# A change to a kernel

A Trainium2 kernel in raw Bass for eight cores. Each change is traced through the code before it is run; then its result is given, and at the end why.

## The inputs

From the reference program:

~~~python
kernel_name = 'mk_sandwich_d1_jaxref_1024_8283ee'
def setup_inputs(seed: int = 0):
    np.random.seed(seed)
    _w = jnp.asarray
    def _L0_attn_setup():
        import jax, jax.numpy as jnp
        import numpy as np
        D_MODEL = 1024
        N_HEADS = 16
        HEAD_DIM = 64
        WINDOW = 512
        ROPE_BASE = 10000.0
        def _rope_tables(L, hd, dtype):
            inv_freq = 1.0 / ROPE_BASE ** (jnp.arange(0, hd, 2, dtype=jnp.float32) / hd)
            freqs = jnp.arange(L, dtype=jnp.float32)[:, None] * inv_freq[None, :]
            cos = jnp.repeat(jnp.cos(freqs), 2, axis=-1).astype(dtype)
            sin = jnp.repeat(jnp.sin(freqs), 2, axis=-1).astype(dtype)
            return (cos, sin)
        def _rotate_half(x):
            x1 = x[..., ::2]
            x2 = x[..., 1::2]
            return jnp.stack((-x2, x1), axis=-1).reshape(x.shape)
        key = jax.random.key(seed)
        k1, k2, k3 = jax.random.split(key, 3)
        x = jax.random.normal(k1, (1, 4096, D_MODEL), jnp.float32)
        w_qkv = jax.random.normal(k2, (D_MODEL, 3 * D_MODEL), jnp.float32) * 0.02
        w_out = jax.random.normal(k3, (D_MODEL, D_MODEL), jnp.float32) * 0.02
        return {'x': x, 'w_qkv': w_qkv, 'w_out': w_out}
    _L0_attn_in = _L0_attn_setup()
    def _L0_ffn_setup():
        import jax, jax.numpy as jnp
        import numpy as np
        DIM = 1024
        def _reference_tuple_inner(x, W_r, W_k, W_v, mu_r, mu_k):
            B, T, C = x.shape
            x_prev = jnp.concatenate([jnp.zeros((B, 1, C), x.dtype), x[:, :-1, :]], axis=1)
            xr = mu_r * x + (1.0 - mu_r) * x_prev
            xk = mu_k * x + (1.0 - mu_k) * x_prev
            r = jax.nn.sigmoid(jnp.einsum('btc,dc->btd', xr, W_r))
            k = jnp.einsum('btc,dc->btd', xk, W_k)
            k_act = jnp.square(jax.nn.relu(k))
            out = r * jnp.einsum('btc,dc->btd', k_act, W_v)
            new_state = x[:, -1, :]
            return (out, new_state)
        key = jax.random.key(seed)
        ks = jax.random.split(key, 6)
        B, T, C = (8, 2048, DIM)
        x = jax.random.normal(ks[0], (B, T, C), dtype=jnp.float32)
        s = 1.0 / np.sqrt(C)
        W_r = jax.random.uniform(ks[1], (C, C), jnp.float32, -s, s)
        W_k = jax.random.uniform(ks[2], (C, C), jnp.float32, -s, s)
        W_v = jax.random.uniform(ks[3], (C, C), jnp.float32, -s, s)
        mu_r = jax.random.uniform(ks[4], (C,), jnp.float32)
        mu_k = jax.random.uniform(ks[5], (C,), jnp.float32)
        return {'x': x, 'W_r': W_r, 'W_k': W_k, 'W_v': W_v, 'mu_r': mu_r, 'mu_k': mu_k}
    _L0_ffn_in = _L0_ffn_setup()
    _d = {
        "L0_attn_x": _L0_attn_in["x"],
        "L0_attn_w_qkv": _L0_attn_in["w_qkv"],
        "L0_attn_w_out": _L0_attn_in["w_out"],
        "L0_ffn_W_r": _L0_ffn_in["W_r"],
        "L0_ffn_W_k": _L0_ffn_in["W_k"],
        "L0_ffn_W_v": _L0_ffn_in["W_v"],
        "L0_ffn_mu_r": _L0_ffn_in["mu_r"],
        "L0_ffn_mu_k": _L0_ffn_in["mu_k"],
    }
    _x0 = _d["L0_attn_x"]
    _d["L0_attn_x"] = jax.random.normal(jax.random.fold_in(jax.random.key(seed), 1), (4, 4096, 1024), dtype=_x0.dtype)
    del _x0
    return _d
~~~

## The kernel

This version passes the check below. Parts that the changes do not touch are left out, as marked.

~~~python
import numpy as np
import ml_dtypes
import concourse.bass as bass
import concourse.mybir as mybir
from concourse.bass_utils import run_bass_kernel_spmd
from contextlib import ExitStack
F32 = mybir.dt.float32
BF16 = mybir.dt.bfloat16
AF = mybir.ActivationFunctionType
ALU = mybir.AluOpType
AX = mybir.AxisListType
bfloat16 = ml_dtypes.bfloat16
D = 1024
NH = 16
HD = 64
EXT = 2560
NT = 20
QT0 = 3
NQ = NT - QT0
OUT_T = 2048
MASKV = -1e30
EPS = 1e-5
R = 6
XR = 5
RV = 6
PR = 4
TS = 16
SEMS = (
    "setup", "masks", "mask0", "mask1", "consts_on", "pzero", "wk", "wv", "wq", "wo", "wfk", "wfr", "wfv",
    "x0", "x1", "x2r", "x3", "x4", "tab0", "tab1", "tab2", "tab3", "spA", "spB",
    "mv1", "rstd1", "xln", "mm", "free0", "free1", "free2", "free3", "free6", "free7", "nat",
    "sc", "mx", "ex", "pt0", "pt1", "pt2", "pt3", "av", "oev",
    "mv2", "rstd2", "nb2", "t1n", "x2",
    "ld0", "ld1", "ld2", "res0", "res1", "res2", "res3", "res4", "res5", "mv3", "rstd3", "xl2", "mix", "relu", "sig", "mv4", "rstd4", "nb4", "t2", "ob", "store0", "store1", "store2", "store3", "store4", "store5",
)
MM_SLOT = {"x": -2, "k0": 1, "k1": 2, "q0": 3, "kt": 6, "q1": 6, "v0": 8, "qt": 9, "v1": 10, "ot": 40,
           "w0": 44, "w1": 47}
STEP_SLOT = {"xload": -23, "tabload": -20, "stats1": -9, "rstd1": -7, "norm1": -6, "stats2a": 45,
             "stats2b": 48, "rstd2": 48, "nb2": 50, "apply2": 51, "add2": 53, "spill": 53}
HEAD_SLOT = {
    0: {"xload": -30, "tabload": -30, "stats1": -14, "rstd1": -12, "norm1": -12, "x": -10,
        "k0": 34, "k1": 35, "kt": 38, "v0": 54, "v1": 61},
    1: {"xload": -29, "tabload": -25, "stats1": -13, "rstd1": -10, "norm1": -10, "x": -8,
        "k0": 37, "k1": 38, "kt": 39, "v0": 62, "v1": 63},
    2: {"xload": -28, "tabload": -24, "stats1": -8, "rstd1": -8, "norm1": -8, "x": -4,
        "k0": 39, "k1": 40, "kt": 42, "v0": 64, "v1": 66},
    3: {"xload": -27, "tabload": -20, "stats1": -7, "rstd1": -5, "norm1": -4, "x": 1,
        "k0": 42, "k1": 46, "kt": 49, "q0": 48, "q1": 49, "qt": 50, "v0": 67, "v1": 68},
}
S_OFF = 12
EX_LAG = 2
PT_LAG = 0
AV_LAG = 8
OEV_LAG = 9
F_OFF = 328
UNITS = ([("fk", i) for i in range(8)] +
         [("fr", 0), ("fr", 1), ("fr", 2), ("fr", 3), ("fv", 0), ("fv", 1), ("fr", 4), ("fr", 5),
          ("fv", 2), ("fv", 3), ("fr", 6), ("fr", 7), ("fv", 4), ("fv", 5), ("fv", 6), ("fv", 7)])
EARLY_SLOT = {"stats3": 54, "rstd3": 56, "norm3": 57, "tx": 59}
MASK_OFF = -8
PREP = 21
ITEM_STEP = 1
ITEM_SLOT = {"ld": -8, "stats3": -2, "rstd3": -1, "norm3": 0, "tx": 3}
MIX0 = 313
MIX0_STEP = 1
MIX_LEAD = 11
OUT_LAG = {"ff": 2, "rstd4": 2, "nb4": 3, "t2": 3, "ob": 6, "store": 14, "res": -5}
WF_SLOT = {"wfk": 303, "wfr": 323, "wfv": 318}
FULL_SLOT = 332
N_FIRST = -30
def slot_table():
    table = {}
    for t in range(NT):
        steps = {} if t < QT0 else {w: TS * t + off for w, off in {**MM_SLOT, **STEP_SLOT}.items()}
        steps.update(HEAD_SLOT.get(t, {}))
        for what, n in steps.items():
            table[(what, n)] = t
    for t in range(4, 8):
        table[("mask", TS * t + MASK_OFF)] = t
    for i in range(5):
        for what, off in EARLY_SLOT.items():
            table[(what, TS * (QT0 + i) + off)] = i
    for i in range(5, 17):
        sup, o = divmod(i - 1, 4)
        for what, off in ITEM_SLOT.items():
            table[(what, F_OFF + 24 * sup - PREP + ITEM_STEP * o + off)] = i
    for c in range(8):
        table[("mix", MIX0 + MIX0_STEP * c)] = c
        for sup in range(1, 4):
            table[("mix", F_OFF + 24 * sup - MIX_LEAD + c)] = 8 * sup + c
    for sup in range(4):
        for i, (kind, j) in enumerate(UNITS):
            n = F_OFF + 24 * sup + i
            table[(kind, n)] = 8 * sup + j
            if kind == "fv":
                table[("ff", n + OUT_LAG["ff"])] = 8 * sup + j
                if j % 2 == 1:
                    for what in ("rstd4", "nb4", "t2", "ob", "store", "res"):
                        table[(what, n + OUT_LAG[what])] = 4 * sup + j // 2
    for what, n in WF_SLOT.items():
        table[(what, n)] = 0
    return table
AT = slot_table()
N_LAST = max(max(n for what, n in AT), TS * (NT - 1) + S_OFF + 15 + max(AV_LAG, OEV_LAG)) + 1
def tile_at(n, what):
    return AT.get((what, n))
def mm_units():
    table, uses, count = {}, {}, 0
    for n in range(N_FIRST, N_LAST):
        for kind in list(MM_SLOT) + ["tx", "fk", "fr", "fv"]:
            t = tile_at(n, kind)
            if t is not None:
                if n < FULL_SLOT:
                    bank = 6 + count % 2
                else:
                    bank = (6, 7, 0, 1, 2, 3)[count % 6]
                table[(kind, t)] = (len(table), bank, uses.get(bank, 0))
                uses[bank] = uses.get(bank, 0) + 1
                count += 1
    return table
MMI = mm_units()
def mm_no(kind, t):
    return MMI[(kind, t)][0] + 1
def pair_no(t, p):
    return (t - QT0) * 8 + p
def head_at(n, lag):
    t, h = divmod(n - lag - S_OFF, TS)
    return (t, h) if QT0 <= t < NT else None
def head_no(t, h):
    return (t - QT0) * 16 + h
def group_no(t, g):
    return (t - QT0) * 4 + g
def rope_no(t, i):
    if t < QT0:
        return 2 * t + i
    return 6 + 4 * (t - QT0) + i
def build_nc():
    nc = bass.Bass("TRN2", target_bir_lowering=False)
    d_x = nc.dram_tensor("x_ext", [EXT, D], F32, kind="ExternalInput").ap()
    d_wqkv = nc.dram_tensor("wqkv", [D, 3 * D], F32, kind="ExternalInput").ap()
    d_wout = nc.dram_tensor("wout", [D, D], F32, kind="ExternalInput").ap()
    d_wr = nc.dram_tensor("wr", [D, D], F32, kind="ExternalInput").ap()
    d_wk = nc.dram_tensor("wk", [D, D], F32, kind="ExternalInput").ap()
    d_wv = nc.dram_tensor("wv", [D, D], F32, kind="ExternalInput").ap()
    d_tabs = nc.dram_tensor("tabs", [128, EXT], F32, kind="ExternalInput").ap()
    d_mus = nc.dram_tensor("mus", [128, 16], F32, kind="ExternalInput").ap()
    d_consts = nc.dram_tensor("consts", [128, 8], F32, kind="ExternalInput").ap()
    d_ident = nc.dram_tensor("ident", [128, 128], BF16, kind="ExternalInput").ap()
    d_mq = nc.dram_tensor("mq", [128, 5 * 640], BF16, kind="ExternalInput").ap()
    d_out = nc.dram_tensor("out", [OUT_T, D], F32, kind="ExternalOutput").ap()
    d_spill = nc.dram_tensor("x2spill", [NQ * 128, D], F32, kind="Internal").ap()
    es = ExitStack()
    S = {n: es.enter_context(nc.semaphore(n)) for n in SEMS}
    nums = sorted(h.num for h in S.values())
    rng = range(nums[0], nums[-1] + 1)
    assert len(nums) == len(rng)
    nc.all_engine_barrier()
    nc.gpsimd.dma_reset(rng)
    nc.gpsimd.sem_clear(rng)
    nc.all_engine_barrier()
    with es:
        consts = es.enter_context(nc.sbuf_tensor("sb_consts", [128, 8], F32))
        mus = es.enter_context(nc.sbuf_tensor("sb_mus", [128, 16], F32))
        ident = es.enter_context(nc.sbuf_tensor("sb_ident", [128, 128], BF16))
        wbig = es.enter_context(nc.sbuf_tensor("wbig", [128, 24 * 1024], BF16))
        CE = consts[:, 2:3]
        CH = consts[:, 3:4]
        def wslice(base, c, lo, n):
            return wbig[:, base * 8192 + c * 1024 + lo:base * 8192 + c * 1024 + lo + n]
        with ExitStack() as p1:
            def sb(name, shape, dt):
                return p1.enter_context(nc.sbuf_tensor(name, shape, dt))
# ... lines 173 to 180 left out
            kqnat = sb("kqnat", [128, 2048], BF16)
            x2T = sb("x2T", [128, 2 * 8 * 520], BF16)
            xr0 = sb("xr0", [128, 4096], BF16)
            xl2a = sb("xl2a", [128, 1024], BF16)
            sneg = sb("sneg", [128, 2 * 1280], F32)
            Pn = sb("Pn", [128, PR * 1280], BF16)
            PT = sb("PT", [128, PR * 1280], BF16)
            onat = sb("onat", [128, 1024], BF16)
            oTs = sb("oTs", [128, 1024], BF16)
            t1 = sb("t1", [128, 1024], F32)
            mqs = sb("mqs", [128, 3 * 640], BF16)
            nm = sb("nm", [128, 32], F32)
            rs = sb("rs", [128, 32], F32)
            rl = sb("rl", [128, 8], F32)
            st1 = sb("st1", [128, 32], F32)
            st2 = sb("st2", [128, 32], F32)
            st3 = sb("st3", [128, 32], F32)
            st4 = sb("st4", [128, 32], F32)
            PS = p1.enter_context(nc.psum_tensor("PS", [128, 4096], F32))
            PSf = PS.ap()
            PSb = PS.ap().bitcast(BF16)
            t1h = t1.ap().bitcast(BF16)
            xln = xll[:, 0:2048]
            xlt = xll[:, 2048:4096]
            tmpA = tmpAB[:, 0:1024]
            tmpB = tmpAB[:, 1024:2048]
            knat = kqnat[:, 0:1024]
            qnat = kqnat[:, 1024:2048]
            dch = xl2a
            qE = qEO[:, 0:2048]
            qO = qEO[:, 2048:4096]
            kaT = xll
            xk_half = (xb.ap().bitcast(BF16)[:, 0:4096], Pn[:, 0:4096])
            xr_half = (xr0[:, 0:4096], PT[:, 0:4096])
            ffb = sneg[:, 0:2048]
            kTf = kT.ap().bitcast(F32)
            rb = qEO.ap().bitcast(F32)
            vf = v_nat.ap().bitcast(F32)
            def mm_col(kind, t):
                return MMI[(kind, t)][1] * 512
            def empty_sem(kind, t):
                return S["free%d" % MMI[(kind, t)][1]]
            def empty_cnt(kind, t):
                return MMI[(kind, t)][2] + 1
            def wait_bank(pe, kind, t):
                bank, uses = MMI[(kind, t)][1:]
                if uses > 0:
                    pe.wait_ge(S["free%d" % bank], uses)
                elif bank < 4:
                    pe.wait_ge(S["mx"], NQ * 16)
            def xsem(t):
                return S[("x0", "x1", "x2r", "x3", "x4")[t % XR]]
            def ptsem(pr):
                return S["pt%d" % (pr % PR)]
            def tabsem(t):
                return S["tab%d" % (t % 4)]
            def spsem(t):
                return S["spA"] if t % 2 == 0 else S["spB"]
            def odd_even_cnt(t, first):
                return 16 * ((t - first) // 2 + 1)
            def x_tile(t):
                return xb[:, (t % XR) * 1024:(t % XR) * 1024 + 1024]
            def xlt_part(t, lo, n):
                if t < 2:
                    return t1h[:, t * 1024 + lo:t * 1024 + lo + n]
                if t < 4:
                    return (onat if t == 2 else oTs)[:, lo:lo + n]
                return xlt[:, (t % 2) * 1024 + lo:(t % 2) * 1024 + lo + n]
            def stat(tab, t, k, n):
                return tab[:, (t % 2) * 16 + k:(t % 2) * 16 + k + n]
            def s_pieces(t, base):
                pieces = []
                for kb in range(5):
                    if t == QT0 and kb == 0:
                        continue
                    col = base + kb * 128
                    slot = (t - 4 + kb) % R
                    if pieces:
                        kb0, col0, n0 = pieces[-1]
                        if col0 // 512 == col // 512 and (t - 4 + kb0) % R + n0 == slot:
                            pieces[-1] = (kb0, col0, n0 + 1)
                            continue
                    pieces.append((kb, col, 1))
                return pieces
            def x2_tile(i):
                if i < 5:
                    return x_tile(i + QT0)
                j = (i - 5) % 3
                return xb[:, 2048:3072] if j == 2 else tmpAB[:, j * 1024:(j + 1) * 1024]
            def xl2_part(i, lo, n):
                if i < 5:
                    return xl2a[:, lo:lo + n]
                return kqnat[:, (i % 2) * 1024 + lo:(i % 2) * 1024 + lo + n]
            def res_tile(g):
                return (kTf if g % 6 < 3 else vf)[:, (g % 3) * 1024:(g % 3) * 1024 + 1024]
            def stat2(tab, i, k, n):
                return tab[:, (i % 2) * 16 + k:(i % 2) * 16 + k + n]
            def spilled(eng, i):
                eng.wait_ge(spsem(i + QT0), odd_even_cnt(i + QT0, QT0))
            def sync_program(sync):
                for dst, src in ((consts, d_consts), (ident, d_ident), (mus, d_mus)):
                    sync.dma_start(out=dst[:], in_=src).then_inc(S["setup"], 16)
                for n in range(N_FIRST, N_LAST):
                    at = head_at(n, PT_LAG)
                    if at is not None and at[1] % 2 == 1:
                        pr = pair_no(at[0], at[1] // 2)
                        sync.wait_ge(S["ex"], 2 * pr + 2)
                        if pr >= PR:
                            sync.wait_ge(S["av"], pr - PR + 1)
                        b = (pr % PR) * 1280
                        sync.dma_start_transpose(out=bass.AP(PT, b, [[PR * 1280, 128], [128, 10], [1, 128]]),
                                                 in_=Pn[:, b:b + 1280]).then_inc(ptsem(pr), 16)
                    t = tile_at(n, "xload")
                    if t is not None:
                        if t >= XR:
                            if t - XR < QT0:
                                sync.wait_ge(S["xln"], t - XR + 1)
                            else:
                                sync.wait_ge(spsem(t - XR), odd_even_cnt(t - XR, QT0))
                            if 0 <= t - XR - QT0 < 5:
                                sync.wait_ge(S["xl2"], t - XR - QT0 + 1)
                        sync.dma_start(out=x_tile(t), in_=d_x[t * 128:(t + 1) * 128, :]).then_inc(xsem(t), 16)
                    if n == 44:
                        sync.wait_ge(S["wk"], 64)
                        sync.dma_start(out=mqs[:, 0:640], in_=d_mq[:, 2560:3200]).then_inc(S["masks"], 16)
                    t = tile_at(n, "mask")
                    if t is not None:
                        if t >= 6:
                            sync.wait_ge(S["mx"], head_no(t - 2, 15) + 1)
                        sync.dma_start(out=mqs[:, 640 * (1 + t % 2):640 * (2 + t % 2)],
                                       in_=d_mq[:, (t - 4) * 640:(t - 3) * 640]).then_inc(S["mask%d" % (t % 2)], 16)
                    t = tile_at(n, "tabload")
                    if t is not None:
                        if t >= 4:
                            done = "k1" if t - 4 < QT0 else "q1"
                            sync.wait_ge(empty_sem(done, t - 4), empty_cnt(done, t - 4))
                        sync.dma_start(out=tabs[:, (t % 4) * 128:(t % 4) * 128 + 128],
                                       in_=d_tabs[:, t * 128:(t + 1) * 128]).then_inc(tabsem(t), 16)
                    t = tile_at(n, "spill")
                    if t is not None:
                        sync.wait_ge(S["x2"], t - QT0 + 1)
                        sync.dma_start(out=d_spill[(t - 3) * 128:(t - 2) * 128, :], in_=x_tile(t)).then_inc(spsem(t), 16)
                    i = tile_at(n, "ld")
                    if i is not None:
                        spilled(sync, i)
                        if i < 7:
                            sync.wait_ge(S["nat"], rope_no(NT - 1, 3) + 1)
                        elif i == 7:
                            spilled(sync, 17 - QT0)
                        else:
                            sync.wait_ge(S["xl2"], i - 2)
                        sync.dma_start(out=x2_tile(i), in_=d_spill[i * 128:(i + 1) * 128, :]).then_inc(
                            S["ld%d" % ((i - 5) % 3)], 16)
                    g = tile_at(n, "res")
                    if g is not None:
                        spilled(sync, g + 1)
                        if g < 3:
                            sync.wait_ge(S["mx"], NQ * 16)
                        elif g < 6:
                            sync.wait_ge(S["av"], NQ * 8)
                        else:
                            sync.wait_ge(S["store%d" % (g % 6)], 16 * (g // 6))
                        sync.dma_start(out=res_tile(g), in_=d_spill[(g + 1) * 128:(g + 2) * 128, :]).then_inc(
                            S["res%d" % (g % 6)], 16)
                    g = tile_at(n, "store")
                    if g is not None:
                        sync.wait_ge(S["ob"], g + 1)
                        sync.dma_start(out=d_out[g * 128:(g + 1) * 128, :], in_=res_tile(g)).then_inc(
                            S["store%d" % (g % 6)], 16)
                for g in range(10, 16):
                    sync.wait_ge(S["store%d" % (g % 6)], 16 * (g // 6 + 1))
            def transposes(pe, kind, t, src, base):
                col = 2 * mm_col(kind, t)
                for c in range(8):
                    last = pe.transpose(PSb[:, col + c * 128:col + (c + 1) * 128],
                                        src[:, base + c * 128:base + (c + 1) * 128], ident[:])
                last.then_inc(S["mm"], 1)
            def product(pe, kind, t, base, lo):
                col = mm_col(kind, t)
                for c in range(8):
                    last = pe.matmul(PSf[:, col:col + 512], xlt_part(t, c * 128, 128),
                                     wslice(base, c, lo, 512), start=(c == 0), stop=(c == 7))
                last.then_inc(S["mm"], 1)
            def scores(pe, t, h):
                no = head_no(t, h)
                if h == 0:
                    pe.wait_ge(empty_sem("kt", t), empty_cnt("kt", t))
                    pe.wait_ge(empty_sem("qt", t), empty_cnt("qt", t))
                if no >= 2:
                    pe.wait_ge(S["mx"], no - 1)
                p, odd = divmod(h, 2)
                qq = qO if odd else qE
                qc = (t % 2) * 1024 + p * 128
                for kb, col, nb in s_pieces(t, odd * 1024):
                    kc = (p * R + (t - 4 + kb) % R) * 128
                    last = pe.matmul(PSf[:, col:col + nb * 128], qq[:, qc:qc + 128],
                                     kT[:, kc:kc + nb * 128], start=True, stop=True)
                last.then_inc(S["sc"], 1)
            def weighted(pe, t, p):
                pr = pair_no(t, p)
                g = p // 2
                first_kb = 1 if t == QT0 else 0
                pe.wait_ge(ptsem(pr), 16 * (pr // PR + 1))
                if p == 0:
                    pe.wait_ge(empty_sem("v1", t), empty_cnt("v1", t))
                if p % 2 == 0 and group_no(t, g) >= 2:
                    pe.wait_ge(S["oev"], group_no(t, g) - 1)
                for odd in range(2):
                    h = 2 * p + odd
                    col = 2048 + (g % 2) * 512 + (h % 4) * 64
                    for kb in range(first_kb, 5):
                        pc = (pr % PR) * 1280 + (odd * 5 + kb) * 128
                        vc = ((t - 4 + kb) % RV) * 1024 + h * 64
                        last = pe.matmul(PSf[:, col:col + 64], PT[:, pc:pc + 128], v_nat[:, vc:vc + 64],
                                         start=(kb == first_kb), stop=(kb == 4))
                last.then_inc(S["av"], 1)
            def tensor_program(pe):
                pe.wait_ge(S["setup"], 48)
                for n in range(N_FIRST, N_LAST):
                    t = tile_at(n, "x")
                    if t is not None:
                        wait_bank(pe, "x", t)
                        pe.wait_ge(S["xln"], t + 1)
                        transposes(pe, "x", t, xln, (t % 2) * 1024)
                    t = tile_at(n, "k0")
                    if t is not None:
                        if t == 0:
                            pe.wait_ge(S["wk"], 64)
                        wait_bank(pe, "k0", t)
                        pe.wait_ge(empty_sem("x", t), empty_cnt("x", t))
                        product(pe, "k0", t, 1, 0)
                    t = tile_at(n, "k1")
                    if t is not None:
                        wait_bank(pe, "k1", t)
                        product(pe, "k1", t, 1, 512)
                    t = tile_at(n, "q0")
                    if t is not None:
                        if t == QT0:
                            pe.wait_ge(S["wq"], 64)
                        wait_bank(pe, "q0", t)
                        product(pe, "q0", t, 0, 0)
                    t = tile_at(n, "kt")
                    if t is not None:
                        wait_bank(pe, "kt", t)
                        pe.wait_ge(S["nat"], rope_no(t, 1) + 1)
                        transposes(pe, "kt", t, knat, 0)
                    t = tile_at(n, "q1")
                    if t is not None:
                        wait_bank(pe, "q1", t)
                        product(pe, "q1", t, 0, 512)
                    t = tile_at(n, "v0")
                    if t is not None:
                        if t == 0:
                            pe.wait_ge(S["wv"], 64)
# ... lines 435 to 437 left out
                    if t is not None:
                        if t == QT0:
                            pe.wait_ge(S["consts_on"], 1)
                        wait_bank(pe, "qt", t)
                        pe.wait_ge(S["nat"], rope_no(t, 3) + 1)
                        transposes(pe, "qt", t, qnat, 0)
                    t = tile_at(n, "v1")
# ... lines 445 to 448 left out
                    if t is not None:
                        wait_bank(pe, "ot", t)
                        pe.wait_ge(S["oev"], group_no(t, 3) + 1)
                        transposes(pe, "ot", t, onat, 0)
                    for h, kind in enumerate(("w0", "w1")):
# ... lines 454 to 468 left out
                    at = head_at(n, AV_LAG)
                    if at is not None and at[1] % 2 == 1:
                        weighted(pe, at[0], at[1] // 2)
                    i = tile_at(n, "tx")
                    if i is not None:
                        wait_bank(pe, "tx", i)
                        pe.wait_ge(S["xl2"], i + 1)
                        col = 2 * mm_col("tx", i)
                        for c in range(8):
                            last = pe.transpose(PSb[:, col + c * 128:col + (c + 1) * 128], xl2_part(i, c * 128, 128),
                                                ident[:])
                        last.then_inc(S["mm"], 1)
                    u = tile_at(n, "fk")
                    if u is not None:
                        sup, j = divmod(u, 8)
                        if u == 0:
                            pe.wait_ge(S["wfk"], 64)
                        if j == 0:
                            pe.wait_ge(S["mix"], sup + 1)
                        wait_bank(pe, "fk", u)
                        col = mm_col("fk", u)
                        for c in range(8):
                            last = pe.matmul(PSf[:, col:col + 512], wslice(1, c, j * 128, 128),
                                             xk_half[sup % 2][:, c * 512:c * 512 + 512], start=(c == 0), stop=(c == 7))
                        last.then_inc(S["mm"], 1)
                    u = tile_at(n, "fr")
                    if u is not None:
                        sup, j = divmod(u, 8)
                        o, h = divmod(j, 2)
                        if u == 0:
                            pe.wait_ge(S["wfr"], 64)
                        wait_bank(pe, "fr", u)
                        col = mm_col("fr", u)
                        for c in range(8):
                            last = pe.matmul(PSf[:, col:col + 512],
                                             xr_half[sup % 2][:, c * 512 + o * 128:c * 512 + o * 128 + 128],
                                             wslice(0, c, h * 512, 512), start=(c == 0), stop=(c == 7))
                        last.then_inc(S["mm"], 1)
                    u = tile_at(n, "fv")
                    if u is not None:
                        sup, j = divmod(u, 8)
# ... lines 510 to 512 left out
                        if j == 0:
                            pe.wait_ge(empty_sem("fk", sup * 8 + 7), empty_cnt("fk", sup * 8 + 7))
                        wait_bank(pe, "fv", u)
                        col = mm_col("fv", u)
                        for c in range(8):
                            last = pe.matmul(PSf[:, col:col + 512], kaT[:, c * 512 + o * 128:c * 512 + o * 128 + 128],
                                             wslice(2, c, h * 512, 512), start=(c == 0), stop=(c == 7))
                        last.then_inc(S["mm"], 1)
            def rope(ve, kind, t, i):
                no = rope_no(t, i)
                base = mm_col(kind, t)
                toff = (no % 2) * 512
                tb = (t % 4) * 128
                if no >= 2:
                    ve.wait_ge(S["nat"], no - 1)
                ve.wait_ge(S["mm"], mm_no(kind, t))
                ve.tensor_tensor(bass.AP(tmpAB, toff, [[2048, 128], [64, 8], [32, 2], [1, 32]]),
# ... lines 530 to 535 left out
            def row_max(ve, t, h):
                no = head_no(t, h)
                lo = 128 if t == QT0 else 0
                mcol = (1 + t % 2 if 4 <= t <= 7 else 0) * 640
                ve.wait_ge(S["sc"], no + 1)
                if no == 0:
                    ve.wait_ge(S["masks"], 16)
                if 4 <= t <= 7 and h == 0:
                    ve.wait_ge(S["mask%d" % (t % 2)], 16 * (t // 2 - 1))
                if no >= 4:
                    ve.wait_ge(S["ex"], no - 3)
                col = (h % 2) * 1024
                dst = (no % 4) * 640
                ve.tensor_tensor_reduce(out=sneg[:, dst + lo:dst + 640], in0=PSf[:, col + lo:col + 640],
                                        in1=mqs[:, mcol + lo:mcol + 640], scale=-0.125, scalar=3e38,
                                        op0=ALU.add, op1=ALU.min,
                                        accum_out=nm[:, (t % 2) * 16 + h:(t % 2) * 16 + h + 1]).then_inc(S["mx"], 1)
            def stats3(ve, i):
                if i < 5:
                    ve.wait_ge(S["x2"], i + 1)
                else:
                    ve.wait_ge(S["ld%d" % ((i - 5) % 3)], 16 * ((i - 5) // 3 + 1))
                ve.bn_stats(stat2(st3, i, 0, 6), x2_tile(i)[:, 0:512])
                ve.bn_stats(stat2(st3, i, 6, 6), x2_tile(i)[:, 512:1024])
                ve.drain()
                ve.bn_aggr(stat2(st3, i, 12, 2), stat2(st3, i, 0, 12)).then_inc(S["mv3"], 1)
            def norm3(ve, i):
                ve.wait_ge(S["rstd3"], i + 1)
                if 1 <= i < 5:
                    ve.wait_ge(S["mm"], mm_no("tx", i - 1))
                elif i >= 7:
                    ve.wait_ge(S["mm"], mm_no("tx", i - 2))
                elif i >= 5:
                    ve.wait_ge(S["mm"], mm_no("qt", NT - 1))
                ve.tensor_scalar(xl2_part(i, 0, 1024), x2_tile(i), stat2(st3, i, 12, 1),
                                 stat2(st3, i, 14, 1), ALU.subtract, ALU.mult).then_inc(S["xl2"], 1)
            def mix_chunk(ve, u):
                sup, c = divmod(u, 8)
                cur = (sup % 2) * 4160
                if c == 0:
                    ve.wait_ge(empty_sem("tx", 4 + 4 * sup), empty_cnt("tx", 4 + 4 * sup))
                    if sup == 0:
                        spilled(ve, 15 - QT0)
# ... lines 579 to 588 left out
                    if sup >= 2:
                        ve.wait_ge(S["mm"], mm_no("fr", (sup - 2) * 8 + 7))
                d = dch[:, (c % 2) * 512:(c % 2) * 512 + 512]
                x = bass.AP(x2T, cur + c * 520 + 8, [[8320, 128], [1, 512]])
# ... lines 593 to 601 left out
            def ff_out(ve, u):
                g, h = divmod(u, 2)
                col = mm_col("fv", u)
                ve.wait_ge(S["mm"], mm_no("fv", u))
                ve.wait_ge(S["sig"], u + 1)
                if u == 0:
                    ve.wait_ge(S["ex"], NQ * 16)
                if h == 0 and g >= 2:
                    ve.wait_ge(S["ob"], g - 1)
                fo = (g % 2) * 1024 + h * 512
                ve.tensor_tensor(ffb[:, fo:fo + 512], PSf[:, col:col + 512],
                                 rb[:, (u % 4) * 512:(u % 4) * 512 + 512], ALU.mult).then_inc(empty_sem("fv", u), 1)
                ve.drain()
                ve.bn_stats(stat2(st4, g, 6 * h, 6), ffb[:, fo:fo + 512])
# ... lines 616 to 618 left out
            def vector_program(ve):
                for n in range(N_FIRST, N_LAST):
# ... lines 621 to 626 left out
                    at = head_at(n, OEV_LAG)
                    if at is not None and at[1] % 4 == 3:
                        t, h = at
                        g = h // 4
# ... lines 631 to 647 left out
                    if t is not None:
# ... lines 649 to 651 left out
                        ve.drain()
                        ve.bn_aggr(stat(st1, t, 12, 2), stat(st1, t, 0, 12)).then_inc(S["mv1"], 1)
                    t = tile_at(n, "norm1")
                    if t is not None:
                        ve.wait_ge(S["rstd1"], t + 1)
                        if t >= 2:
                            ve.wait_ge(S["mm"], mm_no("x", t - 2))
                        ve.tensor_scalar(xln[:, (t % 2) * 1024:(t % 2) * 1024 + 1024], x_tile(t), stat(st1, t, 12, 1),
                                         stat(st1, t, 14, 1), ALU.subtract, ALU.mult).then_inc(S["xln"], 1)
                    t = tile_at(n, "stats2a")
                    if t is not None:
# ... lines 663 to 692 left out
            def rstd_of(sc, tab, t, done):
                sc.activation(stat(tab, t, 14, 1), stat(tab, t, 13, 1), AF.Ln, bias=CE, scale=1.0)
                sc.drain()
                sc.activation(stat(tab, t, 14, 1), stat(tab, t, 14, 1), AF.Exp, bias=0.0, scale=CH).then_inc(S[done], 1)
            def exps(sc, t, h):
                no = head_no(t, h)
                pr = no // 2
                lo = 128 if t == QT0 else 0
                sc.wait_ge(S["mx"], no + 1)
                if no == 0:
                    sc.wait_ge(S["pzero"], 1)
                if h % 2 == 0 and pr >= PR:
                    sc.wait_ge(ptsem(pr), 16 * (pr // PR))
                if h == 0 and t >= QT0 + 2:
                    sc.wait_ge(S["oev"], group_no(t - 2, 3) + 1)
                src = (no % 4) * 640
                dst = (pr % PR) * 1280 + (h % 2) * 640
                hc = (t % 2) * 16 + h
                sc.activation(Pn[:, dst + lo:dst + 640], sneg[:, src + lo:src + 640], AF.Exp,
                              bias=nm[:, hc:hc + 1], scale=-1.0, accum_out=rs[:, hc:hc + 1]).then_inc(S["ex"], 1)
            def x2T_out(sc, i):
                col = 2 * mm_col("tx", i)
                sc.wait_ge(S["mm"], mm_no("tx", i))
                src = PSb[:, col:col + 1024].rearrange("p (c f) -> p c f", c=8)
                if i == 0:
                    dst = bass.AP(x2T, 7, [[8320, 128], [520, 8], [1, 1]])
                    src = src[:, :, 127:128]
                else:
                    sup, o = divmod(i - 1, 4)
                    if sup >= 2 and o == 0:
                        sc.wait_ge(S["mix"], sup - 1)
                    dst = bass.AP(x2T, (sup % 2) * 4160 + 8 + o * 128, [[8320, 128], [520, 8], [1, 128]])
                sc.activation(dst, src, AF.Copy).then_inc(empty_sem("tx", i), 1)
            def kact_out(sc, u):
                sup, j = divmod(u, 8)
                col = mm_col("fk", u)
                sc.wait_ge(S["mm"], mm_no("fk", u))
                sc.activation(PSf[:, col:col + 512], PSf[:, col:col + 512], AF.Relu).then_inc(S["relu"], 1)
                sc.wait_ge(S["relu"], u + 1)
                if sup > 0 and j == 0:
                    sc.wait_ge(S["mm"], mm_no("fv", sup * 8 - 1))
                sc.activation(kaT[:, j * 512:(j + 1) * 512], PSf[:, col:col + 512],
                              AF.Square).then_inc(empty_sem("fk", u), 1)
            def sig_out(sc, u):
                col = mm_col("fr", u)
                r = rb[:, (u % 4) * 512:(u % 4) * 512 + 512]
                sc.wait_ge(S["mm"], mm_no("fr", u))
                if u == 0:
                    sc.wait_ge(S["mx"], NQ * 16)
                if u >= 4:
                    sc.wait_ge(empty_sem("fv", u - 4), empty_cnt("fv", u - 4))
                sc.activation(r, PSf[:, col:col + 512], AF.Exp, bias=0.0, scale=-1.0).then_inc(empty_sem("fr", u), 1)
                sc.drain()
                sc.activation(r, r, AF.Ln, bias=1.0, scale=1.0)
                sc.drain()
                sc.activation(r, r, AF.Exp, bias=0.0, scale=-1.0).then_inc(S["sig"], 1)
            def scalar_program(sc):
                sc.wait_ge(S["setup"], 48)
                for n in range(N_FIRST, N_LAST):
# ... lines 752 to 767 left out
                    for h, kind in enumerate(("v0", "v1")):
                        t = tile_at(n, kind)
                        if t is not None:
                            col = mm_col(kind, t)
                            vc = (t % RV) * 1024 + h * 512
                            sc.wait_ge(S["mm"], mm_no(kind, t))
                            if h == 0 and t - RV >= QT0 - 4 and t >= RV and t - RV + 4 >= QT0:
                                sc.wait_ge(S["av"], pair_no(min(t - RV + 4, NT - 1), 7) + 1)
                            sc.activation(v_nat[:, vc:vc + 512], PSf[:, col:col + 512],
# ... lines 777 to 790 left out
                    for h, kind in enumerate(("w0", "w1")):
                        t = tile_at(n, kind)
                        if t is not None:
                            col = mm_col(kind, t)
                            sc.wait_ge(S["mm"], mm_no(kind, t))
                            if t > QT0 and h == 0:
                                sc.wait_ge(S["x2"], t - QT0)
                            sc.activation(t1[:, h * 512:h * 512 + 512], PSf[:, col:col + 512],
                                          AF.Copy).then_inc(empty_sem(kind, t), 1)
                    u = tile_at(n, "fk")
                    if u is not None:
                        kact_out(sc, u)
                    u = tile_at(n, "fr")
                    if u is not None:
                        sig_out(sc, u)
                    i = tile_at(n, "tx")
                    if i is not None:
                        x2T_out(sc, i)
                    t = tile_at(n, "rstd1")
                    if t is not None:
                        sc.wait_ge(S["mv1"], t + 1)
                        rstd_of(sc, st1, t, "rstd1")
                    t = tile_at(n, "rstd2")
                    if t is not None:
# ... lines 815 to 835 left out
            def weight_load(gp, dst, src, sem):
                for c in range(4):
                    gp.dma_start(out=dst[:, 2 * c:2 * c + 2, :], in_=src[:, 2 * c:2 * c + 2, :]).then_inc(S[sem], 16)
            def gpsimd_program(gp):
                big = wbig.ap().rearrange("p (m c f) -> p m c f", m=3, c=8)
                qkv = d_wqkv.rearrange("(c p) (m f) -> p m c f", p=128, m=3)
                gp.wait_ge(S["x1"], 16)
                weight_load(gp, big[:, 1], qkv[:, 1], "wk")
                weight_load(gp, big[:, 0], qkv[:, 0], "wq")
                weight_load(gp, big[:, 2], qkv[:, 2], "wv")
# ... lines 846 to 848 left out
                for n in range(N_FIRST, N_LAST):
                    for i, kind in ((0, "k0"), (1, "k1"), (2, "q0"), (3, "q1")):
                        t = tile_at(n, kind)
                        if t is not None:
                            no = rope_no(t, i)
                            toff = (no % 2) * 512
                            dst = knat if i < 2 else qnat
                            gp.wait_ge(empty_sem(kind, t), empty_cnt(kind, t))
                            if i == 0 and t > 0:
                                gp.wait_ge(S["mm"], mm_no("kt", t - 1))
                            if i == 2 and t > QT0:
                                gp.wait_ge(S["mm"], mm_no("qt", t - 1))
                            gp.tensor_tensor(dst[:, (i % 2) * 512:(i % 2) * 512 + 512], tmpA[:, toff:toff + 512],
                                             tmpB[:, toff:toff + 512], ALU.add).then_inc(S["nat"], 1)
                    t = tile_at(n, "add2")
                    if t is not None:
# ... lines 865 to 893 left out
def _prep_shared(inputs):
# ... lines 895 to 900 left out
    wq = w_qkv[:, 0:D][:, perm]
    wk = w_qkv[:, D:2 * D][:, perm]
    wv = w_qkv[:, 2 * D:3 * D]
    wqkv_p = np.ascontiguousarray(np.concatenate([wq, wk, wv], axis=1))
    wout = np.ascontiguousarray(inputs["L0_attn_w_out"], dtype=np.float32)
    wr = np.ascontiguousarray(inputs["L0_ffn_W_r"].T, dtype=np.float32)
# ... lines 907 to 911 left out
    ident = np.eye(128, dtype=bfloat16)
    return dict(wqkv=wqkv_p, wout=wout, wr=wr, wk=wkf, wv=wvf, mus=mus, ident=ident)
def _consts_for(half):
    consts = np.zeros((128, 8), np.float32)
    consts[:, 2] = EPS
    consts[:, 3] = -0.5
    return consts
def _tabs_for(pos):
    p = np.maximum(pos, 0).astype(np.float64)
    inv_freq = 1.0 / 10000.0 ** (np.arange(0, HD, 2, dtype=np.float64) / HD)
    fr = p[:, None] * inv_freq[None, :]
    cos = np.cos(fr)
    sin = np.sin(fr)
    t = np.zeros((EXT, 128), np.float32)
    t[:, 0:32] = cos
    t[:, 32:64] = cos
    t[:, 64:96] = -sin
    t[:, 96:128] = sin
    return t
def _tabs_sbufmajor(t):
    out = np.zeros((128, EXT), np.float32)
    for j in range(NT):
        out[:, j * 128:(j + 1) * 128] = t[j * 128:(j + 1) * 128, :]
    return out
def _mq_for(half):
    ii = np.arange(128)
    first = np.where(ii[None, :] >= ii[:, None] + 1, 0.0, MASKV).astype(np.float32)
    diag = np.where(ii[None, :] <= ii[:, None], 0.0, MASKV).astype(np.float32)
    out = np.zeros((128, 5, 640), np.float32)
    out[:, :, 0:128] = first[:, None, :]
    out[:, :, 512:640] = diag[:, None, :]
    if half == 0:
        for q in range(4):
            out[:, q, 0:(4 - q) * 128] = MASKV
    return out.reshape(128, 5 * 640).astype(bfloat16)
def kernel(L0_attn_x, L0_attn_w_qkv, L0_attn_w_out, L0_ffn_W_r, L0_ffn_W_k,
# ... lines 948 to 959 left out
    for core in range(8):
# ... lines 961 to 965 left out
        in_maps.append({
            "x_ext": x_ext,
            "wqkv": sh["wqkv"], "wout": sh["wout"],
            "wr": sh["wr"], "wk": sh["wk"], "wv": sh["wv"],
            "tabs": (tabs_o if half else tabs_e),
            "mus": sh["mus"], "consts": _consts_for(half),
# ... lines 972 to 977 left out
    for core in range(8):
# ... lines 979 to 982 left out
~~~

## The check

Each version is built for the chip and then run in the instruction-level simulator with its race detector on. The run must end, and the outputs must be finite and agree with the reference within bounds. A version can fail by a data race, a semaphore race, a deadlock, NaN or inf, wrong values, a read of memory that it has not written, or a refusal by the build. The simulator fills memory that was never written with NaN and refuses most reads of bytes that still belong to an earlier tile. The race detector takes semaphore waits and drains, with what follows from them, as order. Queue order serves between TensorE's matmuls and transposes, except in the row-tile case below; on another engine it does not order a compute instruction's write after an earlier compute instruction's read, whatever the distance. It also counts as data races, when nothing orders them, two engines on one PSUM bank and 32-partition quadrant, reads included; two matmuls from different row tiles of one tiling mode into one bank and quadrant; and two Pool instructions in which different Q7 cores both read or both write the same 16 partitions, the cores being counted from each operand's start partition. A wait on an engine's compute instruction covers its earlier compute instructions. Most reads of SBUF or PSUM bytes last written under another tensor's name are refused, padding included.

## Change 1, to the kernel above

~~~diff
--- before.py
+++ after.py
@@ -28,7 +28,7 @@
 SEMS = (
     "setup", "masks", "mask0", "mask1", "consts_on", "pzero", "wk", "wv", "wq", "wo", "wfk", "wfr", "wfv",
     "x0", "x1", "x2r", "x3", "x4", "tab0", "tab1", "tab2", "tab3", "spA", "spB",
-    "mv1", "rstd1", "xln", "mm", "free0", "free1", "free2", "free3", "free6", "free7", "nat",
+    "mv1", "rstd1", "xln", "mm", "free0", "free1", "free2", "free3", "free4", "free5", "free6", "free7", "nat",
     "sc", "mx", "ex", "pt0", "pt1", "pt2", "pt3", "av", "oev",
     "mv2", "rstd2", "nb2", "t1n", "x2",
     "ld0", "ld1", "ld2", "res0", "res1", "res2", "res3", "res4", "res5", "mv3", "rstd3", "xl2", "mix", "relu", "sig", "mv4", "rstd4", "nb4", "t2", "ob", "store0", "store1", "store2", "store3", "store4", "store5",
@@ -67,6 +67,7 @@
 OUT_LAG = {"ff": 2, "rstd4": 2, "nb4": 3, "t2": 3, "ob": 6, "store": 14, "res": -5}
 WF_SLOT = {"wfk": 303, "wfr": 323, "wfv": 318}
 FULL_SLOT = 332
+HEAD_END = 60
 N_FIRST = -30
 def slot_table():
     table = {}
@@ -104,13 +105,18 @@
 N_LAST = max(max(n for what, n in AT), TS * (NT - 1) + S_OFF + 15 + max(AV_LAG, OEV_LAG)) + 1
 def tile_at(n, what):
     return AT.get((what, n))
+HEAD_USES = {}
 def mm_units():
     table, uses, count = {}, {}, 0
+    HEAD_USES.clear()
     for n in range(N_FIRST, N_LAST):
         for kind in list(MM_SLOT) + ["tx", "fk", "fr", "fv"]:
             t = tile_at(n, kind)
             if t is not None:
-                if n < FULL_SLOT:
+                if n < HEAD_END:
+                    bank = (6, 7, 0, 1, 2, 3, 4, 5)[count % 8]
+                    HEAD_USES[bank] = uses.get(bank, 0) + 1
+                elif n < FULL_SLOT:
                     bank = 6 + count % 2
                 else:
                     bank = (6, 7, 0, 1, 2, 3)[count % 6]
@@ -226,8 +232,11 @@
                 bank, uses = MMI[(kind, t)][1:]
                 if uses > 0:
                     pe.wait_ge(S["free%d" % bank], uses)
-                elif bank < 4:
+                if bank < 4 and uses == HEAD_USES.get(bank, 0):
                     pe.wait_ge(S["mx"], NQ * 16)
+            def wait_head(pe, bank):
+                if HEAD_USES.get(bank, 0) > 0:
+                    pe.wait_ge(S["free%d" % bank], HEAD_USES[bank])
             def xsem(t):
                 return S[("x0", "x1", "x2r", "x3", "x4")[t % XR]]
             def ptsem(pr):
@@ -299,6 +308,8 @@
                                 sync.wait_ge(spsem(t - XR), odd_even_cnt(t - XR, QT0))
                             if 0 <= t - XR - QT0 < 5:
                                 sync.wait_ge(S["xl2"], t - XR - QT0 + 1)
+                        if t == 4:
+                            sync.wait_ge(S["wk"], 64)
                         sync.dma_start(out=x_tile(t), in_=d_x[t * 128:(t + 1) * 128, :]).then_inc(xsem(t), 16)
                     if n == 44:
                         sync.wait_ge(S["wk"], 64)
@@ -369,6 +380,9 @@
                 if no >= 2:
                     pe.wait_ge(S["mx"], no - 1)
                 p, odd = divmod(h, 2)
+                if no < 2:
+                    wait_head(pe, 2 * odd)
+                    wait_head(pe, 2 * odd + 1)
                 qq = qO if odd else qE
                 qc = (t % 2) * 1024 + p * 128
                 for kb, col, nb in s_pieces(t, odd * 1024):
@@ -383,6 +397,8 @@
                 pe.wait_ge(ptsem(pr), 16 * (pr // PR + 1))
                 if p == 0:
                     pe.wait_ge(empty_sem("v1", t), empty_cnt("v1", t))
+                if p % 2 == 0 and group_no(t, g) < 2:
+                    wait_head(pe, 4 + g)
                 if p % 2 == 0 and group_no(t, g) >= 2:
                     pe.wait_ge(S["oev"], group_no(t, g) - 1)
                 for odd in range(2):
~~~

### Trace

1. The hunks, in the diff's order.
 - `SEMS`: adds "free4" and "free5" between "free3" and "free6".
 - `HEAD_END = 60`: a slot bound.
 - `HEAD_USES`/`mm_units`: for n < 60 the bank is `(6, 7, 0, 1, 2, 3, 4, 5)[count % 8]`. The uses per bank in that range are recorded.
 - `wait_bank`: the `elif bank < 4` becomes `if bank < 4 and uses == HEAD_USES.get(bank, 0)`, on semaphore "mx".
 - `wait_head`: a new wait on `free<bank>` up to the head's uses.
 - Sync program: xload of tile 4 waits for "wk" at 64.
 - `scores`: for `no < 2`, waits on banks 2*odd and 2*odd+1.
 - `weighted`: for `group_no < 2`, waits on bank 4+g.

2. Semaphores. The printed tuple holds 13+11+11+10+5+26 = 76 names after the change, against 256 per core. `S` is built from `SEMS`, and `rng` is taken from the real numbers, so both new ones are cleared before use. This closes.

3. The head table by hand, in the kind order x, k0, k1, q0, kt, q1, v0, qt, v1.
 - Counts 0-3: x(0) n=-10 bank 6; x(1) n=-8 bank 7; x(2) n=-4 bank 0; x(3) n=1 bank 1.
 - Counts 4-7: k0(0) n=34 bank 2; k1(0) n=35 bank 3; k0(1) n=37 bank 4; k1(1) n=38 bank 5.
 - Counts 8-11: kt(0) n=38 bank 6; k0(2) n=39 bank 7; kt(1) n=39 bank 0; k1(2) n=40 bank 1.
 - Counts 12-15: k0(3) n=42 bank 2; kt(2) n=42 bank 3; k1(3) n=46 bank 4; q0(3) n=48 bank 5.
 - Counts 16-19: kt(3) n=49 bank 6; q1(3) n=49 bank 7; qt(3) n=50 bank 0; v0(0) n=54 bank 1.
 The next is v1(0), n=61, count 20, bank 6; then x(4), n=62, bank 7. So `HEAD_USES` is {6:3, 7:3, 0:3, 1:3, 2:2, 3:2, 4:2, 5:2}. `len(table)` still grows in the same order, so every `mm_no` is unchanged.

4. Does every reuse inside the head wait for the former reader? `pe.wait_ge(S["free%d" % bank], uses)` gives: kt(0) free6≥1; k0(2) free7≥1; kt(1) free0≥1; k1(2) free1≥1; k0(3) free2≥1; kt(2) free3≥1; k1(3) free4≥1; q0(3) free5≥1; kt(3) free6≥2; q1(3) free7≥2; qt(3) free0≥2; v0(0) free1≥2. Each value is exactly the count of earlier uses. The next increment of a bank's semaphore comes from a reader of a product issued after that wait, so no wait value can be met by a wrong increment. This holds although ropes (VectorE) and copies (ScalarE) both increment, for example on free1.

5. Could the first use of banks 0-3 now wait for "mx" at 272 and lock? At x(2), uses=0 while `HEAD_USES[0]`=3, so the condition is false. In the head uses is always below `HEAD_USES`. At the first use of bank 0 from `FULL_SLOT` on, uses=3 equals 3, and the wait is free0≥3 together with `NQ * 16` = 272. Banks 1, 2 and 3 match at 3, 2 and 2. Later uses need no second "mx" wait, since PE waits in its own stream. `HEAD_USES` is filled when `MMI` is built, before `build_nc`. This closes.

6. The score banks. The first head is at n = 48+12 = 60 with lag 0, if the omitted call uses that lag as `S_OFF` suggests. Head 0 writes columns 128 to 639, banks 0 and 1; head 1 writes from 1024 on, banks 2 and 3. The waits are free0≥3 (x(2), kt(1), qt(3)), free1≥3 (x(3), k1(2), v0(0)), then free2≥2 and free3≥2. Nothing in the head uses remains uncovered. Head 2 rewrites banks 0-1 after `pe.wait_ge(S["mx"], no - 1)`, mx≥1, head 0's reader. The Trainium skill makes any two engines on one bank and quadrant a collision; the waits separate them.

7. Can free1≥3 fail to arrive? v0(0) is issued by PE at n=54, before the scores at 60. Its copy is the ScalarE line `sc.activation(v_nat[:, vc:vc + 512], ...)` after `mm`, with t=0 and no "av" wait. Nothing printed in it depends on a score. The product itself waits for wv, which GpSimd loads after x1 only. No cycle.

8. The weighted banks. `col = 2048 + (g % 2) * 512` is bank 4 for g=0 and bank 5 for g=1, first reached at n=69. p=0 waits free4≥2 (k0(1), k1(3)); p=2 waits free5≥2 (k1(1), q0(3)). Group 2 waits oev≥1 as before. All four are ropes on VectorE with no dependence on "av". The `start` flag of each chain clears stale bits left by the head's products, so no old sum is added.

9. Did the old two-bank alternation order something else? Question: does head 0 still see kT of tiles 0, 1 and 2? `scores` waits kt(3) on free6≥3, which includes kt(0), and qt(3) on free0≥3, which includes kt(1). kt(2) is on bank 3, and head 0 does not wait there. If one engine evacuates every kt, the wait on kt(3) covers kt(2), as a wait on an engine's compute instruction covers its earlier compute instructions. The evacuation lines are left out, so this rests on that one-kind, one-engine form; a single code block per kind makes another form unlikely.

10. tmpAB and knat. Ropes run in number order 0 to 9; `ve.wait_ge(S["nat"], no - 1)` protects the two halves, and number 2 waits for add 0. Adds wait on `empty_sem(kind, t)`: k0(0) free2≥1, k1(0) free3≥1, k0(1) free4≥1, k1(3) free4≥2, q1(3) free7≥3. knat is guarded by `mm_no("kt", t - 1)` before every k0 add with t > 0. These waits do not depend on the old banks.

11. The borrowed homes of x transposes. x(0) and x(1) go to t1h, x(2) to onat, x(3) to oTs. k0(t) waits `empty_cnt("x", t)`: free6≥1, free7≥1, free0≥1, free1≥1. k1, q and v follow on PE. onat is rewritten only after "av" from n=69 on, with v1(2) issued at 66; t1 and oTs are rewritten after w and ot products from n=88 on. PE starts and completes matmuls in order, by the Trainium skill's tensor engine page, so those increments cover the earlier reads.

12. Tables. tabload(4) at n=44 waits k1(0), free3≥1; tabload(5) waits k1(1), free5≥1; tabload(6) waits k1(2), free1≥2; tabload(7) waits q1(3), free7≥3. Each is the last rope of its tile, and no product it needs hangs on the load it delays.

13. The new wait for "wk". xload(4) is at n=41. GpSimd starts wk after x1≥16, and x1 is issued at n=-29. The four pieces give 64, the full sum. SP waits for the same value at n=44 already, and tiles 0-3 and tables 0-3 are issued at or before n=-20. No cycle, and no destination changes.

14. After the head. v1(0) waits free6≥3 and x(4) waits free7≥3; both banks continue with consistent counts. Banks 4 and 5 never return to `mm_units`, and `MMI` feeds both producer and consumer for the printed kinds. tensor_program, scalar_program, vector_program and rope are partly left out; the printed code names no fixed bank for these products.

15. Weighing. No fault was found. The riskiest new access is head 0's and head 1's score write into banks 0-3, which the head's readers have used; `wait_head(pe, 2 * odd)` and `wait_head(pe, 2 * odd + 1)` close it, with `wait_head(pe, 4 + g)` for the weighted sums. What stays open is the unseen evacuation of kt(2). The forecast is a pass.

Verdict before the run: it passes the check (chance of passing: 90 in 100).

### Result

The version passed the check.

## Why change 1 passed

A near version failed with a data race:

~~~text
PsumBankConflict: PSUM bank conflict (core 0): DVE READ(PS) and the earlier PE WRITE(PS) both use PSUM bank 2, partitions 0-31, and nothing orders them: the earlier instruction is PE instruction #3776 and engine DVE is only synchronized with PE instructions through #3750.
Prior Instruction I-5375 :  PE Matmult out=[dt.float32@PS_set+1024:[[4096, 128], [1, 512]]] in=[dt.bfloat16@wout_b_set+7168:[[8192, 128], [1, 512]], dt.bfloat16@oTs_set+896:[[1024, 128], [1, 128]]] start_tensor_calc=False stop_tensor_calc=True tile_size=(128, 128) tile_position=(0, 0)  update:S[mm]++1
[cut]
~~~

From that version to this one:

~~~diff
--- before.py
+++ after.py
@@ -233,5 +233,5 @@
                 if uses > 0:
                     pe.wait_ge(S["free%d" % bank], uses)
-                if bank < 4 and kind in ("tx", "fk", "fr", "fv") and uses == HEAD_USES.get(bank, 0):
+                if bank < 4 and uses == HEAD_USES.get(bank, 0):
                     pe.wait_ge(S["mx"], NQ * 16)
             def wait_head(pe, bank):
~~~

The easiest place to break is the return of score banks to the product rotation at `FULL_SLOT`. By the printed tables, 226 units precede n=332, so `w0` of tile 18 has count 226 and takes bank 2 (226 % 6 = 4) with `uses` = 2, equal to `HEAD_USES[2]`. PE has just issued tile 19's head 15, number 271, at n=331. Its scores lie in banks 2 and 3, and `scores` has waited only for "mx" at 270.

The line `if bank < 4 and uses == HEAD_USES.get(bank, 0):` makes PE wait for all 17 * 16 = 272 row maxima first. "free2" at 2 covers only the head's readers. No deadlock follows, since every score precedes that wait in PE's stream.

The near version limited the wait to `"tx", "fk", "fr", "fv"`. The product with `wout_b` and `oTs` then skipped it. The message shows this on bank 2, with offset 7168, which fits `w0` at c=7. The DVE reader is likely `row_max` of head 271. Before the change, `elif bank < 4` applied to every kind. The deciding rule, in the message and the skill's PSUM page alike, is that two engines must be ordered per bank and quadrant. `wait_head` orders the opening scores and weighted sums after the borrowed banks' readers.

On a chip. No chip run of this version is shown, and a pass in the simulator leaves that open.

The trace in hindsight. The forecast was right. Step 5 decided the tail by placing free0≥3 and "mx" at 272 on the first later use; it asked about a lock and never named `w0` of tile 18. Steps 3, 4, 6 and 8 closed the head.

Step 2 is false: "13+11+11+10+5+26 = 76 names". The tuple holds 13+11+13+9+5+26 = 77.

Step 6 is false: "head 1 writes from 1024 on". At tile 3 `s_pieces` skips kb 0, so it writes columns 1152 to 1663, still banks 2 and 3.

Step 9 guessed at the left-out kt evacuation, and steps 7 and 14 leaned on partly unseen programs. The pass settles for the simulator that no race arises there.

To carry over. When PSUM banks are lent to another use and later returned, find the first unit of any kind that takes each bank at every handover, and check that it waits for the last reader of the use in between, not only for the bank's own free count.
